# A change to a kernel

A Trainium2 kernel in raw Bass. Each change is traced through the code before it is run; then its result is given, and at the end why.

## The inputs

The reference program's inputs, by name, type and shape:

~~~text
L0_attn_x: float32 [4, 256, 256]
L0_attn_norm1_w: float32 [256]
L0_attn_left_W: float32 [256, 256]
L0_attn_left_b: float32 [256]
L0_attn_right_W: float32 [256, 256]
L0_attn_right_b: float32 [256]
L0_attn_conv_w: float32 [4, 256]
L0_attn_conv_b: float32 [256]
L0_attn_ga_W: float32 [256, 256]
L0_attn_ga_b: float32 [256]
L0_attn_gx_W: float32 [256, 256]
L0_attn_gx_b: float32 [256]
L0_attn_a_param: float32 [256]
L0_attn_out_W: float32 [256, 256]
L0_attn_out_b: float32 [256]
L0_attn_norm2_w: float32 [256]
L0_attn_up1_W: float32 [256, 768]
L0_attn_up1_b: float32 [768]
L0_attn_up2_W: float32 [256, 768]
L0_attn_up2_b: float32 [768]
L0_attn_down_W: float32 [768, 256]
L0_attn_down_b: float32 [256]
L0_ffn_gate_w: float32 [256, 8]
L0_ffn_w1: float32 [8, 256, 1024]
L0_ffn_b1: float32 [8, 1024]
L0_ffn_w2: float32 [8, 1024, 256]
L0_ffn_b2: float32 [8, 256]
L0_c: float32 [4, 256]
L0_wmod: float32 [256, 1536]
~~~

## The kernel

This version passes the check below. Parts that the changes do not touch are left out, as marked.

~~~python
from contextlib import ExitStack
import concourse.bass as bass
from concourse import mybir
ALU = mybir.AluOpType
ACT = mybir.ActivationFunctionType
F32 = mybir.dt.float32
F32R = mybir.dt.float32r
I32 = mybir.dt.int32
BF16 = mybir.dt.bfloat16
# ... lines 10 to 15 stand in the diff
    def take(self, key, drains=1, bank=None):
        b = self.next if bank is None else bank
        self.next = (b + 1) % 8
        self.filled[b] += 1
        self.at[key] = (b, self.filled[b], self.drained[b])
        self.drained[b] += drains
    def loop(self, key, bank):
        self.at[key] = (bank, self.filled[bank], self.drained[bank])
class Steps:
    def __init__(self, engine, sem):
        self.engine, self.sem, self.n = engine, sem, 0
    def mark(self, ins):
        ins.then_inc(self.sem, 1)
        self.n += 1
        return self.n
    def need(self, n):
        self.engine.wait_ge(self.sem, n)
    def link(self, ins):
        self.need(self.mark(ins))
def adaln_block(nc, I, out):
    B, S, D = I["L0_attn_x"].shape
    H = I["L0_attn_left_W"].shape[1]
    F = I["L0_attn_up1_W"].shape[1]
    _, E = I["L0_ffn_gate_w"].shape
    FE = I["L0_ffn_w1"].shape[2]
    T = B * S
    NH = T // HT
    TT = T // P
    TH = HT // P
    BH = HT // S
    KD, KH, KF, KE = D // P, H // P, F // P, FE // P
    TAPS = I["L0_attn_conv_w"].shape[0]
    PAD = TAPS - 1
# ... lines 49 to 57 left out
    order = Order()
    for key in ["cT", "mod_a", ("xh", 0, 0), ("xh", 0, 1), ("ms", 0), "vec", ("rb", 0), ("xh", 1, 0), ("xh", 1, 1)]:
        order.take(key, drains=2 if key[0] in ("xh", "rb") else 1)
# ... lines 61 to 77 left out
    for key in ["mod_b", "gb", "b1"]:
# ... lines 79 to 81 left out
    order.take(("busy", 6), drains=0)
    order.take(("ms2", 0))
    order.take(("busy", 4), drains=0)
    order.take(("rb2", 0), drains=2)
    order.take(("busy", 5), drains=0)
    order.take("gate_sums")
    def take_up(hf, m):
        order.take(("up1", hf, m))
# ... lines 90 to 96 stand in the diff
    def take_xh2(hf):
        for dt in range(KD):
            order.take(("xh2", hf, dt), drains=2)
    def take_biases(hf):
        for p in range(2):
            order.take(("b2", hf, p))
    def take_h2t(hf):
        for p in range(2):
            order.take(("h2t", hf, p))
# ... lines 106 to 113 left out
    order.take(("rb2", 1), drains=2)
    take_up(0, 4)
    for dt in range(KD):
        order.take(("xr", 1, dt))
    take_up(0, 5)
# ... lines 119 to 150 stand in the diff
    ctx = ExitStack()
    with ctx:
        sem = lambda n: ctx.enter_context(nc.semaphore(n))
        bank = [ctx.enter_context(nc.psum_tensor(f"bank{b}", [P, HT], F32)) for b in range(8)]
        filled = [sem(f"bank_filled{b}") for b in range(8)]
        drained = [sem(f"bank_drained{b}") for b in range(8)]
        SA, CA, GA, SB, CB, GB = range(6)
        top = [(nc.sbuf_base + 31) // 32 * 32]
        def at(name, off, shape, dt=F32):
            return nc.alloc_sbuf_tensor_at(name, [P, *shape], dt, offset=off)
# ... lines 161 to 164 left out
        def new(name, shape, dt=F32):
            n = 4
            for s in shape:
                n *= s
            return at(name, region(n), shape, dt)
        ident = new("ident", [P])
# ... lines 171 to 177 left out
        small = new("small", [64])
        c_row = new("c_row", [D])
        cT = new("cT", [KD, B])
        gate_w = new("gate_w", [KD, E])
        b2_row = new("b2_row", [D])
        stat = new("stat", [TT, 6])
        mv = new("mv", [TT, 2])
        std = new("std", [TT])
# ... lines 186 to 192 stand in the diff
        overflow = new("overflow", [1], I32)
        slot_a, slot_b = new("slot_a", [TT], I32), new("slot_b", [TT], I32)
        EXTRA = E + 2
        DX = D + EXTRA
        blank = new("blank", [(CAP + P - 1) // P, EXTRA])
# ... lines 198 to 200 left out
        gate_by_batch, shift_by_batch = [rt[:, n].rearrange("p t e -> p (t e)").rearrange("p (k b e) -> p k b e", k=KD, b=B) for n in (4, 8)]
        gate_sums = new("gate_sums", [2, B, E])
        centred = new("centred", [TH])
        o_xT = top[0]
        xT = new("xT", [KD, T])
        hT = new("hT", [KD, T])
# ... lines 207 to 225 left out
        TB = KD * T * 4
# ... lines 227 to 231 left out
        v_hi, v_lo = at("v_hi", o_r1, [KF, T], F32R), at("v_lo", o_r1 + 3 * TB, [KF, T], F32R)
        HB = HT * 4
        o_t = region(12 * HB)
        tmp = at("tmp", o_t, [12, HT])
        g_tile = [tmp[:, k, :] for k in (0, 1, 8, 9)]
        v_tile = [tmp[:, 4, :], tmp[:, 5, :], v_more[:, 0, :], v_more[:, 1, :]]
# ... lines 238 to 240 left out
        xhat = at("xhat", o_t + 6 * HB, [TT, D])
        o_rbuf = region(max(4 * BH * (S + PAD), TT * DX) * 4)
        rbuf = at("rbuf", o_rbuf, [4, BH, S + PAD])
        e_raw1 = at("e_raw1", o_raw, [EPACK])
        e_raw2 = at("e_raw2", o_raw + EB, [EPACK])
# ... lines 246 to 252 stand in the diff
        g_hi = at("g_hi", o_r1, [KE, T], F32R)
        g_lo = at("g_lo", o_r1 + KE * T * 4, [KE, T], F32R)
        g_raw = at("g_raw", o_r1 + 2 * KE * T * 4, [4, HT])
        acc = at("acc", o_xT, [TT, D])
        assert 2 * KE * T * 4 + 4 * HB <= 2 * KF * T * 4 + 12 * HB
        w1_hi, w1_lo, w2_hi, w2_lo = [], [], [], []
# ... lines 259 to 287 left out
        def C(name, k=0):
            return cols[:, row[name] + k:row[name] + k + 1]
        def M(which, dt, b):
            return mod[:, 2 * which + dt, b:b + 1]
# ... lines 292 to 296 left out
        x_in = [sem(f"x_in{h}") for h in range(NH)]
        vec_in, c_in, ffn_in = sem("vec_in"), sem("c_in"), sem("ffn_in")
        wmod_in, wmod2_in, wmod3_in, vec2_in = sem("wmod_in"), sem("wmod2_in"), sem("wmod3_in"), sem("vec2_in")
        a_in = [sem(f"a_in_{n}") for n, _ in first]
# ... lines 301 to 306 left out
        mv_done, std_done, xhat_done = sem("mv_done"), sem("std_done"), sem("xhat_done")
        square_done, rinv_done = sem("square_done"), sem("rinv_done")
        n_hi_done, n_lo_done = sem("n_hi_done"), sem("n_lo_done")
        conv_done = sem("conv_done")
# ... lines 311 to 317 stand in the diff
        overflow_done, slots_done = sem("overflow_done"), sem("slots_done")
        rest_done = sem("rest_done")
        marks_done, blank_done, blank_in = sem("marks_done"), sem("blank_done"), sem("blank_in")
# ... lines 321 to 327 stand in the diff
        y_added = [sem(f"y_added{s}") for s in range(2)]
# ... lines 329 to 335 left out
        dve_step, pool_step = sem("dve_step"), sem("pool_step")
        acc_done = sem("acc_done")
# ... lines 338 to 344 stand in the diff
        gb_table = nc.dram_tensor("gb_table", (B, D), F32, kind="Internal").ap()
        def overflowed(engine):
            engine.wait_ge(overflow_done, 1)
            return engine.value_load(overflow[0:1, 0:1], min_val=0, max_val=1)
# ... lines 349 to 355 left out
        def _(sp):
# ... lines 357 to 394 left out
            sp.dma_start(gb_table, c_row[0:B, :]).then_inc(table_in, 16)
            sp.wait_ge(table_in, 16)
            sp.dma_start(gbb[:].rearrange("p b d -> p (b d)"),
                         gb_table.rearrange("(o b) d -> o (b d)", o=1).to_broadcast([P, B * D])).then_inc(gbb_in, 16)
# ... lines 399 to 401 left out
            with sp.If(ov == 0):
                def rows_of(buf, e, room):
                    r = buf[e * room:e * room + CAP]
                    return r[0:whole].rearrange("(k p) d -> p k d", p=P), r[whole:CAP].rearrange("(c o) d -> c o d", o=1)
                def load_x(e):
                    a, b = rows_of(x_rows[:, 0:D], e, T)
                    sp.dma_start(xe_tok[e % 2][:, 0:ST - 1, :], a).then_inc(xe_in[e % 2], 16)
                    sp.dma_start(xe_tok[e % 2][0:LAST, ST - 1:ST, :], b).then_inc(xe_in[e % 2], 16)
# ... lines 410 to 417 stand in the diff
                load_x(1)
                sp.wait_ge(rest_done, TT // 2)
                sp.dma_start(out_view, x2_tok[:]).then_inc(base_in, 16)
                b5, turned, _ = order.at[("rest", 1)]
# ... lines 422 to 429 left out
                        load_w2(e + 2)
# ... lines 431 to 438 stand in the diff
                load_w1(0)
# ... lines 440 to 450 left out
                sp.wait_ge(stored, 16 * NH)
        @block.tensor
        def _(pe):
            def begin(key):
                b, _, need = order.at[key]
                if need:
                    pe.wait_ge(drained[b], need)
                return b, bank[b]
            def end(ins, b):
                ins.then_inc(filled[b], 1)
            def until_drained(key, times=1):
                b, _, before_ = order.at[key]
                pe.wait_ge(drained[b], before_ + times)
# ... lines 464 to 535 left out
            def stay_busy(key, w, n):
                b, ps = begin(key)
                for k in range(n):
                    ins = nc.tensor.matmul(ps[:], w[:, 0:P], w[:, 0:HT], start=True, stop=True)
                end(ins, b)
# ... lines 541 to 591 left out
            def up(hf, m):
                pe.wait_ge(n_hi_done, KD * (hf + 1))
                pe.wait_ge(n_lo_done, KD * (hf + 1))
                product(("up1", hf, m), wm(0, KD)(m), split_of(n_hi, n_lo, hf), KD)
                product(("up2", hf, m), wm(1, KD)(m), split_of(n_hi, n_lo, hf), KD)
            def down(hf, dts=range(KD)):
                wm_ready(3)
                for dt in dts:
                    w, v = wm(2, KF)(dt), split_of(v_hi, v_lo, hf)
                    b, ps = begin(("down", hf, dt))
                    for c in range(KF):
                        pe.wait_ge(v_hi_done, KF * hf + c + 1)
                        pe.wait_ge(v_lo_done, KF * hf + c + 1)
# ... lines 605 to 607 left out
            def to_tokens(key, hf, src):
                for p in range(2):
                    b, ps = begin((key, hf, p))
                    for q in range(2):
                        for dt in range(KD):
                            t = hf * TH + 2 * p + q
# ... lines 614 to 634 stand in the diff
                    transposes(("xh2", hf, dt), lambda j: xhat2[:, j, dt * P:(dt + 1) * P], TH, P)
            def h2_to_tokens(hf):
                for dt in range(KD):
                    until_drained(("xh2", hf, dt), 2)
                to_tokens("h2t", hf, hT)
            def places(hf):
                pe.wait_ge(consts2_done, 3)
                pe.wait_ge(sel_done, hf + 1)
                sel = sel_16
                b, ps = begin(("places", hf))
                t0 = hf * TH
                nc.tensor.matmul(ps[:, 0:TH * E], earlier[:], sel[:, t0:t0 + TH, :].rearrange("p t e -> p (t e)"), start=True, stop=False)
                nc.tensor.matmul(ps[:, TH * E:(TH + 1) * E], all_ones[:], sel[:, t0 + TH - 1, :], start=False, stop=False)
                for t in range(t0 + TH - 1):
                    a = max(t + 1 - t0, 0)
                    n = TH + 1 - a
                    ins = nc.tensor.matmul(ps[:, a * E:(a + n) * E].rearrange("p (t e) -> p t e", e=E), all_ones[:],
                                           sel[:, t:t + 1, :].to_broadcast([P, n, E]), start=False, stop=(t == t0 + TH - 2))
                end(ins, b)
            def turn_weights(hf):
                pe.wait_ge(top_done, 3 * hf + 3)
                b, ps = begin(("cwT", hf))
                for j in range(TH):
                    ins = nc.tensor.transpose(ps[0:E, j * P:(j + 1) * P], rt[:, 5, hf * TH + j, :], ident[:])
                end(ins, b)
# ... lines 660 to 675 left out
            up(0, 4)
            x_blocks("xr", 1, x_tok)
            up(0, 5)
# ... lines 679 to 708 stand in the diff
                with pe.Fori(0, E) as e:
                    pe.wait_ge(e1_hi_done, e + 1)
                    pe.wait_ge(e1_lo_done, e + 1)
                    for n in range(NH * KE):
                        hf, f = n // KE, n % KE
                        b, _, need = order.at[("s1", n % 4)]
                        pe.wait_ge(drained[b], e * (NH * KE // 4) + need + n // 4)
# ... lines 716 to 721 left out
                    for t8 in range(TT):
# ... lines 723 to 726 left out
                        b, _, need = order.at[("rest", t8 % 4)]
# ... lines 728 to 790 left out
        def _(act):
            def full(key):
                b, n, _ = order.at[key]
                act.wait_ge(filled[b], n)
                return b, bank[b]
            def until_drained(key, times=1):
                b, _, before_ = order.at[key]
                act.wait_ge(drained[b], before_ + times)
# ... lines 799 to 809 left out
            def ln_root(n):
                hf = (n - 1) % NH
                act.wait_ge(mv_done, n)
                nc.scalar.activation(std[:, hf * TH:(hf + 1) * TH], mv[:, hf * TH:(hf + 1) * TH, 1], ACT.Sqrt,
                                     bias=eps_ln).then_inc(std_done, 1)
# ... lines 815 to 889 left out
            act.wait_ge(y_done, KH)
# ... lines 891 to 911 stand in the diff
                for dt in range(KD):
                    b, ps = full(("xh2", hf, dt))
                    for q in range(BH):
# ... lines 915 to 931 stand in the diff
                nc.scalar.activation(rt[:, 1, ts, :], rt[:, 0, ts, :], ACT.Exp).then_inc(exp_done, 1)
            def keep_weights(hf):
                b, ps = full(("cwT", hf))
                nc.scalar.activation(cwT[0:E, hs[hf]], ps[0:E, :], ACT.Copy).then_inc(drained[b], 1)
# ... lines 936 to 940 left out
            def w1_hi_of(e):
                act.wait_ge(raw1_in, (e + 1) * 16)
                nc.scalar.activation(w1_hi[e % 2][:], e_raw1[:].rearrange("p (k n) -> p k n", k=KD), ACT.Copy).then_inc(w1_hi_done, 1)
# ... lines 944 to 950 stand in the diff
                if n == 2:
# ... lines 952 to 955 left out
                if n == 4:
                    hi_of_n(1, ("rb2", 1))
# ... lines 958 to 978 stand in the diff
            keep_biases(1)
# ... lines 980 to 986 stand in the diff
                        nc.scalar.activation(n_hi[:, dt, hs[hf]], hT[:, dt, hs[hf]], ACT.Copy).then_inc(h2_hi, 1)
                act.wait_ge(rest_done, TT // 2)
                with act.Fori(0, E) as e:
# ... lines 990 to 993 left out
                    for n in range(NH * KE):
                        hf, f = n // KE, n % KE
                        b, base, before_ = order.at[("s1", n % 4)]
                        act.wait_ge(filled[b], e * (NH * KE // 4) + base + n // 4 + 1)
                        act.wait_ge(g_free, e * NH * KE + n + 1)
                        nc.scalar.activation(g_raw[:, n % 4, :], bank[b][:], ACT.Gelu,
                                             bias=b1_now[:, f:f + 1]).then_inc(drained[b], 1)
# ... lines 1001 to 1005 left out
            def x_hi(e):
                for dt in range(KD):
                    b, base, _ = order.at[("rest", dt)]
                    act.wait_ge(filled[b], e + base + 1)
                    nc.scalar.activation(xe_hi[e % 2][:, dt, :], bank[b][:, 0:CAP], ACT.Copy).then_inc(xe_hi_done, 1)
            def own_gelu(e, f):
                b, base, _ = order.at[("s1", f % 4)]
# ... lines 1013 to 1050 left out
        def _(dve):
            st = Steps(dve, dve_step)
            def full(key):
                b, n, _ = order.at[key]
                dve.wait_ge(filled[b], n)
                return b, bank[b]
            def until_drained(key, times=1):
                b, _, before_ = order.at[key]
                dve.wait_ge(drained[b], before_ + times)
# ... lines 1060 to 1067 left out
            def ln_stats(tile):
                for j, src in tile:
                    last = nc.vector.bn_stats(stat[:, j, :], src)
                st.link(last)
                for j, _ in tile:
                    last = nc.vector.bn_aggr(mv[:, j, :], stat[:, j, :])
                last.then_inc(mv_done, 1)
# ... lines 1075 to 1237 left out
            dve.sem_inc(gb_bounded, 1)
            def v_of(n):
                hf, m = n // KF, n % KF
                until_drained(("up1", hf, m))
                b, ps = full(("up2", hf, m))
                if n >= 4:
# ... lines 1244 to 1261 stand in the diff
                    b, ps = full(("x2t", hf, p))
                    tiles += [(hf * TH + 2 * p + q, ps[:, q * D:(q + 1) * D]) for q in range(2)]
                return tiles
            def second_norm(hf):
                tiles = x2_tiles(hf)
                ln_apply(tiles, xhat2, hf + 3, [order.at[("x2t", hf, p)][0] for p in range(2)], first=hf * TH)
                until_drained(("x2t", hf, 0))
                until_drained(("x2t", hf, 1))
                dve.sem_inc(xhat_done, 1)
            def token_logits(hf):
# ... lines 1272 to 1283 left out
                if hf:
                    inverse(hf)
                    nc.vector.scalar_tensor_tensor(out=centred[:], in0=mv[:, ts, 0], scalar=-1.0, in1=rstd[:, ts],
                                                   op0=ALU.mult, op1=ALU.mult).then_inc(centred_done, 1)
# ... lines 1288 to 1296 left out
            def choose(hf):
                ts = slice(hf * TH, (hf + 1) * TH)
                pe_ = rt[:, 0, ts, :]
                mine = pe_.rearrange("p t (e o) -> p t e o", o=1).to_broadcast([P, TH, E, E])
# ... lines 1301 to 1312 stand in the diff
                nc.vector.tensor_scalar(sel_16[:, ts, :], rank, 2.0, None, ALU.is_lt).then_inc(sel_done, 1)
                st.link(nc.vector.tensor_scalar(sel, rank, 2.0, None, ALU.is_lt))
            def centre(hf):
                ts = slice(hf * TH, (hf + 1) * TH)
                st.link(nc.vector.tensor_reduce(big[:, ts], rt[:, 0, ts, :], mybir.AxisListType.X, ALU.max))
                nc.vector.tensor_tensor(rt[:, 0, ts, :], rt[:, 0, ts, :], across(big[:, ts]), ALU.subtract).then_inc(top_done, 1)
            def weights(hf):
                ts = slice(hf * TH, (hf + 1) * TH)
                dve.wait_ge(exp_done, hf + 1)
                st.link(nc.vector.tensor_tensor(rt[:, 3, ts, :], rt[:, 6, ts, :], rt[:, 1, ts, :], ALU.mult))
                st.link(nc.vector.tensor_reduce(big[:, ts], rt[:, 3, ts, :], mybir.AxisListType.X, ALU.add))
                st.link(nc.vector.reciprocal(big[:, ts], big[:, ts]))
                nc.vector.tensor_tensor(h2_rows[:, ts, D:D + E], rt[:, 3, ts, :], across(big[:, ts]), ALU.mult).then_inc(top_done, 1)
                nc.vector.tensor_tensor(rt[:, 5, ts, :], rt[:, 3, ts, :], across(big[:, ts]), ALU.mult).then_inc(top_done, 1)
# ... lines 1327 to 1346 stand in the diff
                                        ALU.subtract).then_inc(w1_lo_done, 1)
            def w2_lo_of(e):
# ... lines 1349 to 1354 stand in the diff
                    b, ps = full("gate_sums")
                    nc.vector.tensor_copy(gate_sums[:], ps[:, 0:2 * B * E].rearrange("p (g b e) -> p g b e", g=2, b=B)).then_inc(drained[b], 1)
# ... lines 1357 to 1360 left out
                if n == 3:
                    rms_apply(("rb2", 1), 1, ("out", 1), "norm2_w")
# ... lines 1363 to 1394 stand in the diff
                for k in range(2):
# ... lines 1396 to 1402 stand in the diff
                    bits = biases[:, 2 * p:2 * p + 2, :]
                    st.link(nc.vector.tensor_tensor(bits, bits, h2_rows[:, 2 * p:2 * p + 2, 0:D], ALU.add))
                    st.link(nc.vector.tensor_tensor(bits, bits, g, ALU.mult))
                    nc.vector.tensor_tensor(x2_tok[:, 2 * p:2 * p + 2, :], x2_tok[:, 2 * p:2 * p + 2, :], bits, ALU.add).then_inc(rest_done, 1)
            dve.wait_ge(rest_done, TT // 2)
            at_branch = st.n
            ov = overflowed(dve)
            with dve.If(ov == 0):
                def x_lo(e):
                    for dt in range(KD):
                        b, base, _ = order.at[("rest", dt)]
                        dve.wait_ge(xe_hi_done, e * KD + dt + 1)
                        nc.vector.tensor_tensor(xe_lo[e % 2][:, dt, :], bank[b][:, 0:CAP], xe_hi[e % 2][:, dt, :].bitcast(F32), ALU.subtract).then_inc(xe_lo_done, 1)
# ... lines 1416 to 1419 left out
                def keep_y(e, k):
                    n = P if k < ST - 1 else LAST
                    b, base, _ = order.at[("rest", 2 + k % 2)]
# ... lines 1423 to 1453 left out
            with dve.Else():
# ... lines 1455 to 1460 left out
                with dve.Fori(0, E) as e:
# ... lines 1462 to 1467 left out
                    for t8 in range(TT):
                        b, base, before_ = order.at[("rest", t8 % 4)]
# ... lines 1470 to 1474 left out
                        dve.sem_inc(acc_turn, 1)
                for t in range(TT):
                    st.link(nc.vector.tensor_tensor(acc[:, t, :], acc[:, t, :], gbb[:, t * P // S, :], ALU.mult))
                    nc.vector.tensor_tensor(acc[:, t, :], acc[:, t, :], x2_tok[:, t, :], ALU.add).then_inc(acc_done, 1)
        @block.gpsimd
        def _(pool):
            hs = [slice(h * HT, (h + 1) * HT) for h in range(NH)]
            load_vectors(pool, names[1::2], vec2_in)
            nc.gpsimd.memset(ident[:], 0.0).then_inc(ident_done, 1)
            pool.wait_ge(ident_done, 1)
            nc.gpsimd.affine_select(out=ident[:], in_=ident[:], compare_op=ALU.not_equal, fill=1.0, base=0,
                                    pattern=[[-1, P]], channel_multiplier=1).then_inc(ident_done, 1)
            nc.gpsimd.memset(all_ones[:], 1.0).then_inc(consts2_done, 1)
            nc.gpsimd.memset(earlier[:], 1.0).then_inc(consts2_done, 1)
# ... lines 1489 to 1497 stand in the diff
            nc.gpsimd.iota(blank[:].bitcast(I32)[:, :, E:E + 1], [[P, ST], [1, 1]], base=T, channel_multiplier=1).then_inc(blank_done, 1)
            def until_drained(key, times=1):
                b, _, before_ = order.at[key]
                pool.wait_ge(drained[b], before_ + times)
            def lo(dst, whole, hi, done):
                nc.gpsimd.tensor_tensor(dst, whole, hi.bitcast(F32), ALU.subtract).then_inc(done, 1)
            pool.wait_ge(conv_done, NH * KH)
# ... lines 1505 to 1511 stand in the diff
            def scatter(t, slots_, done):
                nc.gpsimd.indirect_dma_start(x_rows, bass.IndirectOffsetOnAxis(ap=slots_[:, t:t + 1], axis=0), h2_rows[:, t, :], None).then_inc(done, 16)
            def to_experts(hf):
                for p in range(2):
                    until_drained(("h2t", hf, p))
# ... lines 1517 to 1523 stand in the diff
            pool.wait_ge(rows_filled, 16)
# ... lines 1525 to 1531 left out
            with pool.If(ov == 0):
                spans = [(k, P if k < ST - 1 else LAST) for k in range(ST)]
                ids = meta[:].bitcast(I32)
                def gather_gb(e):
                    pool.wait_ge(meta_in[e], 32)
                    if e >= 2:
                        for j, per in ((2, 2), (3, 1)):
                            b, _, before_ = order.at[("rest", j)]
# ... lines 1540 to 1543 left out
                def add_y(e):
                    if e >= 1:
                        pool.wait_ge(y_added[(e - 1) % 2], 16 * ST * ((e - 1) // 2 + 1))
                    for k, n in spans:
                        b, _, before_ = order.at[("rest", 2 + k % 2)]
                        pool.wait_ge(drained[b], before_ + e * (1 if k % 2 else 2) + k // 2 + 1)
                        nc.gpsimd.indirect_dma_start(out_rows, bass.IndirectOffsetOnAxis(ap=ids[0:n, e, k, E:E + 1], axis=0),
                                                     y_tok[e % 2][0:n, k, :], None, compute_op=ALU.add).then_inc(y_added[e % 2], 16)
# ... lines 1552 to 1554 left out
                for e in range(E):
                    add_y(e)
# ... lines 1557 to 1563 stand in the diff
                    lo(e1_lo[:], e_raw1[:].rearrange("p (k n) -> p k n", k=KD), e1_hi[:], e1_lo_done)
# ... lines 1565 to 1581 left out
~~~

## The check

Each version is built for the chip and then run in the instruction-level simulator with its race detector on. The run must end, and the outputs must be finite and agree with the reference within bounds. A version can fail by a data race, a semaphore race, a deadlock, NaN or inf, wrong values, a read of memory that it has not written, or a refusal by the build. The simulator fills memory that was never written with NaN and refuses most reads of bytes that still belong to an earlier tile. The race detector takes semaphore waits and drains, with what follows from them, as order. Queue order serves between TensorE's matmuls and transposes, except in the row-tile case below; on another engine it does not order a compute instruction's write after an earlier compute instruction's read, whatever the distance. It also counts as data races, when nothing orders them, two engines on one PSUM bank and 32-partition quadrant, reads included; two matmuls from different row tiles of one tiling mode into one bank and quadrant; and two Pool instructions in which different Q7 cores both read or both write the same 16 partitions, the cores being counted from each operand's start partition. A wait on an engine's compute instruction covers its earlier compute instructions. Most reads of SBUF or PSUM bytes last written under another tensor's name are refused, padding included.

## Change 1, to the kernel above

~~~diff
--- before.py
+++ after.py
@@ -10,6 +10,8 @@
 P = 128
 HT = 512
 CAP = 320
+TIE = 2.0 ** -120
+BELOW_TIE = TIE * (1 - 2.0 ** -24)
 class Order:
     def __init__(self):
         self.filled, self.drained, self.at, self.next = [0] * 8, [0] * 8, {}, 0
@@ -90,7 +92,7 @@
         order.take(("up2", hf, m))
     def take_down(hf):
         for dt in range(KD):
-            order.take(("down", hf, dt))
+            order.take(("down", hf, dt), drains=2)
     def take_x2t(hf):
         for p in range(2):
             order.take(("x2t", hf, p), drains=2)
@@ -119,32 +121,38 @@
     take_up(1, 0)
     take_down(0)
     take_up(1, 1)
-    take_up(1, 2)
     take_x2t(0)
     order.take(("logits", 0))
+    take_up(1, 2)
     take_up(1, 3)
+    take_xh2(0)
     take_up(1, 4)
+    take_h2t(0)
     take_up(1, 5)
-    take_xh2(0)
-    order.take(("down", 1, 0))
-    take_h2t(0)
     order.take(("places", 0))
-    order.take(("down", 1, 1))
-    take_x2t(1)
-    order.take(("logits", 1))
+    take_down(1)
     order.take(("cwT", 0))
-    order.take(("busy", 1), drains=0, bank=6)
-    order.take(("xh2", 1, 0), drains=2, bank=6)
-    order.take(("xh2", 1, 1), drains=2)
-    order.take(("places", 1))
-    order.take(("busy", 3), drains=0, bank=4)
-    order.next = 1
-    order.take(("h2t", 1, 0))
-    order.take(("h2t", 1, 1), bank=4)
-    take_biases(0)
-    order.take(("cwT", 1))
-    take_biases(1)
-    order.take(("busy", 2), drains=0)
+    first_bank = order.next
+    def take_at(key, n, drains=1):
+        order.take(key, drains=drains, bank=(first_bank + n) % 8)
+    for p in range(2):
+        order.take(("x2t", 1, p))
+    take_at(("logits", 1), 2)
+    take_at(("busy", 1), 3, 0)
+    take_at(("xh2", 1, 0), 3, KD)
+    take_at(("places", 1), 4, 2)
+    take_at(("xh2", 1, 1), 5, KD)
+    take_at(("busy", 3), 6, 0)
+    take_at(("h2t", 1, 0), 6)
+    take_at(("busy", 7), 7, 0)
+    take_at(("h2t", 1, 1), 7)
+    take_at(("b2", 0, 0), 2)
+    take_at(("b2", 0, 1), 4)
+    take_at(("cwT", 1), 3)
+    take_at(("b2", 1, 0), 5)
+    take_at(("b2", 1, 1), 2)
+    for n in range(TH + 1):
+        take_at(("paced", n), 4, 0)
     for j in range(4):
         order.loop(("s1", j), j)
         order.loop(("rest", j), 4 + j)
@@ -186,7 +194,7 @@
         rstd = new("rstd", [TT])
         rms = new("rms", [2, TH])
         rinv = new("rinv", [2, TH])
-        before = new("before", [E, E])
+        margin = new("margin", [E, E])
         earlier, all_ones = new("earlier", [P], BF16), new("all_ones", [P], BF16)
         sel_16 = new("sel_16", [TT, E], BF16)
         slot_base = new("slot_base", [E])
@@ -246,7 +254,7 @@
         assert 4 * EB <= 6 * NM * 4 and 2 * EB <= 3 * NM * 4
         e1_hi, e1_lo = at("e1_hi", o_wm, [KD, FE], F32R), at("e1_lo", o_wm + EB, [KD, FE], F32R)
         e2_hi, e2_lo = at("e2_hi", o_wm + 2 * EB, [KE, D], F32R), at("e2_lo", o_wm + 3 * EB, [KE, D], F32R)
-        rank_tmp = at("rank_tmp", o_t + 8 * HB, [2 * TH * E * E])
+        rank_tmp = at("rank_tmp", o_t + 6 * HB, [TH * E * E])
         cwT = at("cwT", o_r1 + 3 * TB, [T])
         xhat2 = at("xhat2", o_t + 10 * HB, [TH, D])
         biases = at("biases", o_r1, [TT, D])
@@ -311,7 +319,7 @@
         lru_out, root_out = sem("lru_out"), sem("root_out")
         y_done = sem("y_done")
         v_hi_done, v_lo_done = sem("v_hi_done"), sem("v_lo_done")
-        x2_done = sem("x2_done")
+        norm2_done = sem("norm2_done")
         h2_hi, h2_lo = sem("h2_hi"), sem("h2_lo")
         top_done, exp_done = sem("top_done"), sem("exp_done")
         consts2_done, sel_done = sem("consts2_done"), sem("sel_done")
@@ -321,7 +329,7 @@
         table_in, base_in, spare_in = sem("table_in"), sem("base_in"), sem("spare_in")
         meta_in, gb_in = [sem(f"meta_in{e}") for e in range(E)], [sem(f"gb_in{s}") for s in range(2)]
         rows_filled = sem("rows_filled")
-        a_scattered, b_scattered = [sem(f"a_scattered{h}") for h in range(NH)], [sem(f"b_scattered{h}") for h in range(NH)]
+        a_scattered, b_scattered = [sem(f"a_scattered{t}") for t in range(TT)], [sem(f"b_scattered{h}") for h in range(NH)]
         xe_in = [sem(f"xe_in{s}") for s in range(2)]
         xe_hi_done, xe_lo_done = sem("xe_hi_done"), sem("xe_lo_done")
         own_hi_done, own_lo_done = sem("own_hi_done"), sem("own_lo_done")
@@ -338,7 +346,7 @@
         g_free, acc_turn = sem("g_free"), sem("acc_turn")
         gelu_ready, gates_scaled, centred_done = sem("gelu_ready"), sem("gates_scaled"), sem("centred_done")
         bias_done, gb_bounded, gbb_in = sem("bias_done"), sem("gb_bounded"), sem("gbb_in")
-        abs_done, x2_half = sem("abs_done"), sem("x2_half")
+        abs_done = sem("abs_done")
         def three(m, n):
             return ((m[0], n[0]), (m[0], n[1]), (m[1], n[0]))
         x_rows = nc.dram_tensor("x_rows", (E * T, DX), F32, kind="Internal").ap()
@@ -410,8 +418,8 @@
                     a, b = rows_of(x_rows[:, D:DX], e, T)
                     sp.dma_start(meta[:, e, 0:ST - 1, :], a).then_inc(meta_in[e], 16)
                     sp.dma_start(meta[0:LAST, e, ST - 1:ST, :], b).then_inc(meta_in[e], 16)
-                for hf in range(NH):
-                    sp.wait_ge(a_scattered[hf], 16 * TH)
+                for t in range(TT):
+                    sp.wait_ge(a_scattered[t], 16)
                 load_x(0)
                 for hf in range(NH):
                     sp.wait_ge(b_scattered[hf], 16 * TH)
@@ -431,8 +439,9 @@
                 for s in range(2):
                     sp.wait_ge(y_added[s], 16 * ST * (E // 2))
             with sp.Else():
+                for t in range(TT):
+                    sp.wait_ge(a_scattered[t], 16)
                 for hf in range(NH):
-                    sp.wait_ge(a_scattered[hf], 16 * TH)
                     sp.wait_ge(b_scattered[hf], 16 * TH)
                 sp.wait_ge(w1_hi_done, 2)
                 sp.wait_ge(w2_hi_done, 1)
@@ -614,21 +623,38 @@
                             ins = nc.tensor.transpose(ps[:, q * D + dt * P:q * D + (dt + 1) * P], src[:, dt, t * P:(t + 1) * P], ident[:])
                     end(ins, b)
             def x2_and_logits(hf, dt):
-                pe.wait_ge(x2_done, KD * hf + dt + 1)
-                for p in range(2):
-                    b, ps = begin(("x2t", hf, p)) if dt == 0 else (order.at[("x2t", hf, p)][0], bank[order.at[("x2t", hf, p)][0]])
+                def bank_of(key):
+                    return begin(key) if dt == 0 else (order.at[key][0], bank[order.at[key][0]])
+                lb, logits = bank_of(("logits", hf))
+                for p in range(BH):
+                    until_drained(("down", hf, dt), p + 1)
+                    b, ps = bank_of(("x2t", hf, p))
                     for q in range(2):
                         t = hf * TH + 2 * p + q
                         ins = nc.tensor.transpose(ps[:, q * D + dt * P:q * D + (dt + 1) * P], xT[:, dt, t * P:(t + 1) * P], ident[:])
                     if dt == KD - 1:
                         end(ins, b)
-                b, ps = begin(("logits", hf)) if dt == 0 else (order.at[("logits", hf)][0], bank[order.at[("logits", hf)][0]])
                 for j in range(TH):
                     t = hf * TH + j
-                    ins = nc.tensor.matmul(ps[:, j * E:(j + 1) * E], xT[:, dt, t * P:(t + 1) * P], gate_by_batch[:, dt, t * P // S, :],
+                    ins = nc.tensor.matmul(logits[:, j * E:(j + 1) * E], xT[:, dt, t * P:(t + 1) * P], gate_by_batch[:, dt, t * P // S, :],
                                            start=(dt == 0 and j == 0), stop=(dt == KD - 1 and j == TH - 1))
                 if dt == KD - 1:
-                    end(ins, b)
+                    end(ins, lb)
+            def xhat2_rows(q):
+                b, ps = begin(("xh2", 1, q))
+                for j in range(2):
+                    pe.wait_ge(norm2_done, 2 * q + j + 1)
+                    for dt in range(KD):
+                        ins = nc.tensor.transpose(ps[:, dt * S + j * P:dt * S + (j + 1) * P], xhat2[:, 2 * q + j, dt * P:(dt + 1) * P], ident[:])
+                end(ins, b)
+            def h2_rows_of(q):
+                until_drained(("xh2", 1, q), KD)
+                b, ps = begin(("h2t", 1, q))
+                for j in range(2):
+                    for dt in range(KD):
+                        t = TH + 2 * q + j
+                        ins = nc.tensor.transpose(ps[:, j * D + dt * P:j * D + (dt + 1) * P], hT[:, dt, t * P:(t + 1) * P], ident[:])
+                end(ins, b)
             def xhat2_blocks(hf):
                 pe.wait_ge(xhat_done, hf + 3)
                 for dt in range(KD):
@@ -679,30 +705,37 @@
             up(1, 0)
             down(0)
             up(1, 1)
-            up(1, 2)
             for dt in range(KD):
                 x2_and_logits(0, dt)
+            up(1, 2)
             up(1, 3)
+            xhat2_blocks(0)
             up(1, 4)
+            h2_to_tokens(0)
             up(1, 5)
-            xhat2_blocks(0)
+            places(0)
             down(1, [0])
-            h2_to_tokens(0)
-            places(0)
             down(1, [1])
+            turn_weights(0)
             x2_and_logits(1, 0)
-            turn_weights(0)
             x2_and_logits(1, 1)
             pe.wait_ge(w1_hi_done, 1)
-            stay_busy(("busy", 1), w1_hi[0].rearrange("p k n -> p (k n)"), 11)
-            xhat2_blocks(1)
+            any_w1 = w1_hi[0].rearrange("p k n -> p (k n)")
+            stay_busy(("busy", 1), any_w1, 8)
+            xhat2_rows(0)
             places(1)
-            stay_busy(("busy", 3), w1_hi[0].rearrange("p k n -> p (k n)"), 4)
-            h2_to_tokens(1)
+            xhat2_rows(1)
+            stay_busy(("busy", 3), any_w1, 3)
+            h2_rows_of(0)
+            stay_busy(("busy", 7), any_w1, 4)
+            h2_rows_of(1)
             second_biases(0)
             turn_weights(1)
             second_biases(1)
-            stay_busy(("busy", 2), w1_hi[0].rearrange("p k n -> p (k n)"), 30)
+            for n in range(TH):
+                pe.wait_ge(a_scattered[TH + n], 16)
+                stay_busy(("paced", n), any_w1, 4)
+            stay_busy(("paced", TH), any_w1, 7)
             def all_experts():
                 pe.wait_ge(h2_hi, NH * KD)
                 pe.wait_ge(h2_lo, NH * KD)
@@ -891,21 +924,22 @@
             def v_hi_of(n):
                 until_drained(("up2", n // KF, n % KF))
                 nc.scalar.activation(v_hi[:, n % KF, hs[n // KF]], v_tile[n % 4], ACT.Copy).then_inc(v_hi_done, 1)
-            def up_gelu(n):
+            def up_gelu(n, last=True):
                 b, ps = full(("up1", n // KF, n % KF))
                 if n >= 4:
                     until_drained(("up2", (n - 4) // KF, (n - 4) % KF))
                 nc.scalar.activation(g_tile[n % 4], ps[:], ACT.Gelu, bias=C("up1_b", n % KF)).then_inc(drained[b], 1)
-                if n >= 1:
+                if n >= 1 and last:
                     v_hi_of(n - 1)
             def keep_x2(hf):
                 for p in range(2):
-                    until_drained(("x2t", hf, p))
+                    if hf == 0:
+                        until_drained(("x2t", hf, p))
                     b, ps = full(("x2t", hf, p))
                     nc.scalar.activation(x2_tok[:, hf * TH + 2 * p:hf * TH + 2 * p + 2, :], ps[:].rearrange("p (q d) -> p q d", q=2),
                                          ACT.Copy).then_inc(drained[b], 1)
-            def keep_h2(hf):
-                for p in range(2):
+            def keep_h2(hf, ps_=range(2)):
+                for p in ps_:
                     b, ps = full(("h2t", hf, p))
                     nc.scalar.activation(h2_rows[:, hf * TH + 2 * p:hf * TH + 2 * p + 2, 0:D], ps[:].rearrange("p (q d) -> p q d", q=2), ACT.Copy).then_inc(drained[b], 1)
             def modulate2(hf):
@@ -915,17 +949,17 @@
                         bb = hf * BH + q
                         nc.scalar.activation(hT[:, dt, bb * S:(bb + 1) * S], ps[:, q * S:(q + 1) * S], ACT.Identity,
                                              scale=M(CB, dt, bb), bias=M(SB, dt, bb)).then_inc(drained[b], 1)
+            def modulate_last():
+                b, ps = full(("xh2", 1, 1))
+                for dt in range(KD):
+                    nc.scalar.activation(hT[:, dt, T - S:T], ps[:, dt * S:(dt + 1) * S], ACT.Identity,
+                                         scale=M(CB, dt, B - 1), bias=M(SB, dt, B - 1)).then_inc(drained[b], 1)
             def norm2(hf):
                 act.wait_ge(centred_done, 1)
                 for j in range(TH):
                     b, ps = full(("x2t", hf, j // 2))
-                    ins = nc.scalar.activation(xhat2[:, j, :], ps[:, j % 2 * D:(j % 2 + 1) * D], ACT.Identity,
-                                               scale=rstd[:, hf * TH + j:hf * TH + j + 1], bias=centred[:, j:j + 1])
-                    if j % 2:
-                        ins.then_inc(drained[b], 1)
-                for p in range(2):
-                    until_drained(("x2t", hf, p))
-                act.sem_inc(xhat_done, 1)
+                    nc.scalar.activation(xhat2[:, j, :], ps[:, j % 2 * D:(j % 2 + 1) * D], ACT.Identity,
+                                         scale=rstd[:, hf * TH + j:hf * TH + j + 1], bias=centred[:, j:j + 1]).then_inc(norm2_done, 1)
             def numerators(hf):
                 ts = slice(hf * TH, (hf + 1) * TH)
                 act.wait_ge(top_done, 3 * hf + 1)
@@ -944,7 +978,7 @@
             def w2_hi_of(e):
                 act.wait_ge(raw2_in, (e + 1) * 16)
                 nc.scalar.activation(w2_hi[e % 2][:], e_raw2[:].rearrange("p (k n) -> p k n", k=KE), ACT.Copy).then_inc(w2_hi_done, 1)
-            for n in range(NH * KF):
+            for n in range(NH * KF - 1):
                 up_gelu(n)
                 if n == 1:
                     squares(1, "out", 1)
@@ -958,21 +992,25 @@
                     keep_x(1)
                 if n == KF:
                     w1_hi_of(0)
+                if n == KF + 1:
+                    ln_root(3)
+                if n == KF + 2:
+                    keep_x2(0)
                 if n == KF + 3:
-                    ln_root(3)
-                if n == KF + 4:
-                    keep_x2(0)
+                    modulate2(0)
+            keep_h2(0)
+            v_hi_of(NH * KF - 2)
+            numerators(0)
+            up_gelu(NH * KF - 1, False)
             v_hi_of(NH * KF - 1)
-            modulate2(0)
-            keep_h2(0)
             w2_hi_of(0)
-            numerators(0)
             keep_weights(0)
             ln_root(4)
             norm2(1)
-            modulate2(1)
             numerators(1)
-            keep_h2(1)
+            keep_h2(1, [0])
+            modulate_last()
+            keep_h2(1, [1])
             keep_x2(1)
             keep_biases(0)
             keep_weights(1)
@@ -980,7 +1018,7 @@
             w1_hi_of(1)
             nc.scalar.activation(centred[:], centred[:], ACT.Gelu).then_inc(gelu_ready, 1)
             def all_experts():
-                b, n, _ = order.at[("busy", 2)]
+                b, n, _ = order.at[("paced", TH)]
                 act.wait_ge(filled[b], n)
                 for hf in range(NH):
                     for dt in range(KD):
@@ -1244,18 +1282,25 @@
                     dve.wait_ge(v_lo_done, n - 3)
                 nc.vector.scalar_tensor_tensor(out=v_tile[n % 4], in0=ps[:], scalar=C("up2_b", m), in1=g_tile[n % 4],
                                                op0=ALU.add, op1=ALU.mult).then_inc(drained[b], 1)
+            def rest_of_x2(hf):
+                for dt in range(KD):
+                    until_drained(("xr", hf, dt))
+                    for q in range(BH):
+                        bb = hf * BH + q
+                        cs = slice(bb * S, (bb + 1) * S)
+                        st.mark(nc.vector.tensor_scalar(tmp[:, 2 + dt, q * S:(q + 1) * S], hT[:, dt, cs], C("down_b", dt), M(GA, dt, bb), ALU.add, ALU.mult))
+                    st.need(st.n)
+                    st.mark(nc.vector.tensor_tensor(xT[:, dt, hs[hf]], xT[:, dt, hs[hf]], tmp[:, 2 + dt, :], ALU.add))
+                return st.n
             def x2_of(hf, dts=range(KD)):
+                st.need(rest_ready[hf])
                 for dt in dts:
                     b, ps = full(("down", hf, dt))
-                    nc.vector.scalar_tensor_tensor(out=tmp[:, 2 + dt, :], in0=ps[:], scalar=C("down_b", dt), in1=hT[:, dt, hs[hf]],
-                                                   op0=ALU.add, op1=ALU.add).then_inc(drained[b], 1)
-                    until_drained(("down", hf, dt))
                     for q in range(BH):
                         bb = hf * BH + q
                         xs = xT[:, dt, bb * S:(bb + 1) * S]
-                        ins = nc.vector.scalar_tensor_tensor(out=xs, in0=tmp[:, 2 + dt, q * S:(q + 1) * S], scalar=M(GA, dt, bb), in1=xs,
-                                                             op0=ALU.mult, op1=ALU.add)
-                        ins.then_inc(x2_done if q else x2_half, 1)
+                        nc.vector.scalar_tensor_tensor(out=xs, in0=ps[:, q * S:(q + 1) * S], scalar=M(GA, dt, bb), in1=xs,
+                                                       op0=ALU.mult, op1=ALU.add).then_inc(drained[b], 1)
             def x2_tiles(hf):
                 tiles = []
                 for p in range(2):
@@ -1301,12 +1346,9 @@
                 other = pe_.rearrange("p t (o e) -> p t o e", o=1).to_broadcast([P, TH, E, E])
                 half = TH * E * E
                 beats = rank_tmp[:, 0:half].rearrange("p (t e o) -> p t e o", t=TH, e=E)
-                ties = rank_tmp[:, half:2 * half].rearrange("p (t e o) -> p t e o", t=TH, e=E)
-                st.mark(nc.vector.tensor_tensor(beats, other, mine, ALU.is_gt))
-                st.link(nc.vector.tensor_tensor(ties, other, mine, ALU.is_equal))
+                st.link(nc.vector.tensor_tensor(beats, other, mine, ALU.subtract))
                 dve.wait_ge(ident_done, 3)
-                st.link(nc.vector.tensor_tensor(ties, ties, before[:].rearrange("p (t e) o -> p t e o", t=1).to_broadcast([P, TH, E, E]), ALU.mult))
-                st.link(nc.vector.tensor_tensor(beats, beats, ties, ALU.add))
+                st.link(nc.vector.tensor_tensor(beats, beats, margin[:].rearrange("p (t e) o -> p t e o", t=1).to_broadcast([P, TH, E, E]), ALU.is_gt))
                 rank = rt[:, 2, ts, :]
                 st.link(nc.vector.tensor_reduce(rank, beats, mybir.AxisListType.X, ALU.add))
                 sel = rt[:, 6, ts, :]
@@ -1327,20 +1369,22 @@
             def slots(hf):
                 ts = slice(hf * TH, (hf + 1) * TH)
                 b, ps = full(("places", hf))
-                if hf == NH - 1:
-                    most = small[:, 32:33]
-                    st.link(nc.vector.tensor_reduce(most, ps[:, TH * E:(TH + 1) * E], mybir.AxisListType.X, ALU.max))
-                    nc.vector.tensor_scalar(overflow[:], most, float(CAP), None, ALU.is_gt).then_inc(overflow_done, 1)
                 slot, sel = rt[:, 7, ts, :], rt[:, 6, ts, :]
                 st.need(slot_base_ready)
                 nc.vector.tensor_tensor(slot, ps[:, 0:TH * E].rearrange("p (t e) -> p t e", e=E),
                                         slot_base[:].rearrange("p (t e) -> p t e", t=1).to_broadcast([P, TH, E]), ALU.add).then_inc(drained[b], 1)
+                if hf == NH - 1:
+                    most = small[:, 32:33]
+                    nc.vector.tensor_reduce(most, ps[:, TH * E:(TH + 1) * E], mybir.AxisListType.X, ALU.max).then_inc(drained[b], 1)
                 until_drained(("places", hf))
                 st.link(nc.vector.tensor_tensor(slot, slot, sel, ALU.mult))
                 st.mark(nc.vector.tensor_reduce(high[:, ts], slot, mybir.AxisListType.X, ALU.max))
                 st.link(nc.vector.tensor_reduce(both[:, ts], slot, mybir.AxisListType.X, ALU.add))
                 nc.vector.scalar_tensor_tensor(out=slot_a[:, ts], in0=both[:, ts], scalar=-1.0, in1=high[:, ts], op0=ALU.add, op1=ALU.subtract).then_inc(slots_done, 1)
                 nc.vector.tensor_scalar(slot_b[:, ts], high[:, ts], -1.0, None, ALU.add).then_inc(slots_done, 1)
+                if hf == NH - 1:
+                    until_drained(("places", hf), 2)
+                    nc.vector.tensor_scalar(overflow[:], most, float(CAP), None, ALU.is_gt).then_inc(overflow_done, 1)
             def w1_lo_of(e):
                 dve.wait_ge(w1_hi_done, e + 1)
                 nc.vector.tensor_tensor(w1_lo[e % 2][:], e_raw1[:].rearrange("p (k n) -> p k n", k=KD), w1_hi[e % 2][:].bitcast(F32),
@@ -1349,6 +1393,7 @@
                 dve.wait_ge(w2_hi_done, e + 1)
                 nc.vector.tensor_tensor(w2_lo[e % 2][:], e_raw2[:].rearrange("p (k n) -> p k n", k=KE), w2_hi[e % 2][:].bitcast(F32),
                                         ALU.subtract).then_inc(w2_lo_done, 1)
+            rest_ready = {}
             for n in range(KF + 1):
                 v_of(n)
                 if n == 0:
@@ -1363,32 +1408,37 @@
                     m_lo(2)
                 if n == 4:
                     rms_lo(("rb2", 1), 1, 2)
-            until_drained(("xr", 0, 0))
-            until_drained(("xr", 0, 1))
-            x2_of(0)
+                if n == 5:
+                    rest_ready[0] = rest_of_x2(0)
+            x2_of(0, [0])
+            rest_ready[1] = rest_of_x2(1)
+            x2_of(0, [1])
             v_of(KF + 1)
             until_drained("gate_sums")
             w1_lo_of(0)
+            ln_stats(x2_tiles(0))
+            second_norm(0)
             v_of(KF + 2)
-            ln_stats(x2_tiles(0))
+            token_logits(0)
             v_of(KF + 3)
-            second_norm(0)
-            token_logits(0)
-            v_of(KF + 4)
-            v_of(KF + 5)
-            until_drained(("up2", 1, KF - 1))
             choose(0)
             centre(0)
-            until_drained(("xr", 1, 0))
-            until_drained(("xr", 1, 1))
+            v_of(KF + 4)
+            weights(0)
+            slots(0)
+            v_of(KF + 5)
+            dve.wait_ge(v_lo_done, NH * KF - 1)
+            dve.wait_ge(v_hi_done, NH * KF)
+            nc.vector.tensor_tensor(v_lo[:, KF - 1, hs[1]], v_tile[(NH * KF - 1) % 4], v_hi[:, KF - 1, hs[1]].bitcast(F32), ALU.subtract).then_inc(v_lo_done, 1)
             x2_of(1, [0])
-            slots(0)
-            weights(0)
             x2_of(1, [1])
             ln_stats(x2_tiles(1))
             token_logits(1)
             choose(1)
             centre(1)
+            b, ps = full(("xh2", 1, 0))
+            for dt in range(KD):
+                nc.vector.tensor_scalar(hT[:, dt, BH * S:(BH + 1) * S], ps[:, dt * S:(dt + 1) * S], M(CB, dt, BH), M(SB, dt, BH), ALU.mult, ALU.add).then_inc(drained[b], 1)
             slots(1)
             weights(1)
             for hf in range(NH):
@@ -1396,7 +1446,7 @@
                     p = 2 * hf + k
                     until_drained(("b2", hf, k))
                     until_drained(("h2t", hf, k))
-                    until_drained(("x2t", hf, 1), 2)
+                    until_drained(("x2t", hf, 1), 1 if hf else 2)
                     if p == 0:
                         dve.wait_ge(gbb_in, 16)
                     g = gbb[:, 2 * p * P // S:2 * p * P // S + 1, :].to_broadcast([P, 2, D])
@@ -1489,9 +1539,9 @@
             pool.wait_ge(consts2_done, 2)
             nc.gpsimd.affine_select(out=earlier[:], in_=earlier[:], compare_op=ALU.is_gt, fill=0.0, base=0,
                                     pattern=[[1, P]], channel_multiplier=-1).then_inc(consts2_done, 1)
-            nc.gpsimd.memset(before[:], 1.0).then_inc(pool_step, 1)
+            nc.gpsimd.memset(margin[:], -TIE).then_inc(pool_step, 1)
             pool.wait_ge(pool_step, 1)
-            nc.gpsimd.affine_select(out=before[:], in_=before[:], compare_op=ALU.is_gt, fill=0.0, base=0,
+            nc.gpsimd.affine_select(out=margin[:], in_=margin[:], compare_op=ALU.is_gt, fill=BELOW_TIE, base=0,
                                     pattern=[[1, E], [-1, E]], channel_multiplier=0).then_inc(ident_done, 1)
             nc.gpsimd.memset(blank[:], 0.0).then_inc(blank_done, 1)
             pool.wait_ge(blank_done, 1)
@@ -1505,7 +1555,7 @@
             marks = h2_rows[:].bitcast(I32)
             nc.gpsimd.iota(marks[:, :, D + E:D + E + 1], [[P, TT], [1, 1]], base=0, channel_multiplier=1).then_inc(marks_done, 1)
             nc.gpsimd.iota(marks[:, :, D + E + 1:DX], [[1, TT // (S // P)], [0, S // P]], base=0, channel_multiplier=0).then_inc(marks_done, 1)
-            for n in range(NH * KF):
+            for n in range(NH * KF - 1):
                 hf, m = n // KF, n % KF
                 pool.wait_ge(v_hi_done, n + 1)
                 lo(v_lo[:, m, hs[hf]], v_tile[n % 4], v_hi[:, m, hs[hf]], v_lo_done)
@@ -1517,7 +1567,7 @@
                 pool.wait_ge(top_done, 3 * hf + 2)
                 pool.wait_ge(slots_done, 2 * hf + 1)
                 for j in range(TH):
-                    scatter(hf * TH + j, slot_a, a_scattered[hf])
+                    scatter(hf * TH + j, slot_a, a_scattered[hf * TH + j])
                 pool.wait_ge(slots_done, 2 * hf + 2)
                 for j in range(TH):
                     scatter(hf * TH + j, slot_b, b_scattered[hf])
@@ -1557,7 +1607,7 @@
                     if e + 2 < E:
                         gather_gb(e + 2)
             with pool.Else():
-                b, n, _ = order.at[("busy", 2)]
+                b, n, _ = order.at[("paced", TH)]
                 pool.wait_ge(filled[b], n)
                 with pool.Fori(0, E) as e:
                     pool.wait_ge(e1_hi_done, e + 1)
~~~

### Trace

1. Hunks in order.
- Constants `TIE`, `BELOW_TIE`.
- `down` takes drains=2. The bank plan from `take_up(1, 1)` on is rewritten with `take_at`.
- `margin` replaces `before`. `rank_tmp` moves to slot 6 of the `o_t` region at half size.
- `norm2_done` comes in, `x2_done` and `x2_half` go. `a_scattered` becomes one semaphore per tile, and SP waits follow.
- PE: `x2_and_logits`, `xhat2_rows`, `h2_rows_of`, new issue order, paced busy groups.
- ACT: the up loop stops at 10, second-norm work moves earlier, `modulate_last`, `norm2` with per-tile increments.
- DVE: `rest_of_x2`, shorter `x2_of`, two-step ranking, `slots` reordered, last `v_lo`, half of the last modulation.
- Pool: `margin`, 11 `v_lo` pieces, per-tile scatter semaphores, the `paced` key.

2. Sizes. KD=2 and BH=2 follow from HT=512 with S=D=256. B=4, T=1024, NH=2, TT=8, TH=4, and KF=6 fits the loop constants.

3. Bank plan. Number from `up1(1,0)`=a0: down(0) a2,a3; up(1,1) a4,a5; x2t(0) a6,a7; logits a8; up(1,2) a9,a10; up(1,3) a11,a12; xh2(0) a13,a14; up(1,4) a15,a16; h2t(0) a17,a18; up(1,5) a19,a20; places a21; down(1) a22,a23; cwT a24; then offsets 0 to 7 are a25 to a32. PE issues in exactly that order. Offset 2 follows a19, offset 3 a20, offset 4 a21, offset 5 a22, offset 6 a23, offset 7 a24. Each has a drainer: gelu 11, `v_of(11)`, `slots(0)`, two `x2_of` drains twice over, `keep_weights(0)`.

4. Can the early order deadlock? ACT n=7 stops in `ln_root(3)` for `mv_done` 3. DVE reaches `ln_stats` after `v_of(7)`, which needs gelu 7 and `up2(1,1)`, both issued. `second_norm(0)` then drains x2t once, and ACT n=8 `keep_x2(0)` drains it again. That frees a14 and a15. `up2(1,4)` on a16 needs logits drained: `token_logits(0)` follows `v_of(8)`. ACT n=9 `modulate2(0)` needs xh2(0), which PE issues before `up(1, 4)`. No cycle.

5. Middle part. DVE `weights(0)` waits for `exp_done` 1. ACT gives it after `v_hi_of(10)`, which needs `v_of(10)`, already issued by DVE. `slots(0)` waits for places(0), issued after `up(1, 5)`, whose banks a19 and a20 need gelu 9 and `v_of(9)`. Closed.

6. Last `v_lo`. Pool does n=0..10, giving 11. DVE waits `v_lo_done, NH * KF - 1` = 11 and `v_hi_done` 12, subtracts from `v_tile[3]`, and raises the count to 12. PE `down(1)` at c=5 needs 12. Pool's increments all precede the DVE one through the wait of 11, so no two increments compete.

7. `x2_of`. Old value: (down + bias + hT)·gate + x. New: `rest_of_x2` puts (hT+bias)·gate + x into xT, then ps·gate is added. Same algebra. `st.need(rest_ready[hf])` orders the xT read. Each q increments `drained`, and PE waits `until_drained(("down", hf, dt), p + 1)`; tiles 2p, 2p+1 are exactly batch p. For p=0 the wait is 1, for p=1 it is 2, before logits reads both.

8. tmp[2+dt] reuse. hf 1 rewrites tmp[2] after hf 0 read it on DVE. `x2_of(0, [0])` between them needs `rest_ready[0]`, the mark of the last such read. Ordered. Does the first use at n==5 clash with an earlier reader? In the old code its first use came after `v_of(6)`, whose `full` on `up2(1,0)` follows PE's wait on `n_lo_done`. Now it comes before. `rms_lo(("rb2", 1), 1, 2)` at n==4 has its body left out, so whether it reads slots 2 and 3 is not shown. This stays an open risk, not a finding.

9. `rank_tmp` at slot 6: g tiles are 0,1,8,9, v tiles 4,5 plus `v_more`, xhat2 10,11. TH·E·E floats stay clear of slot 8 for E up to 16. The removed wait on `up2(1, KF-1)` guarded slot 8, no longer touched. Old `xhat` bytes are only written over, under the new name.

10. Ranking. `margin[e,o]` is -2^-120 where e>o, otherwise just below 2^-120. Difference 0 counts for o<e only, as before; e=o gives false. Both constants are normal fp32. The in-place steps use `st.link`, and `ident_done` 3 guards the table.

11. `norm2(1)`. It reads x2t(1) after `centred_done`, which DVE raises after `ln_stats`, so ACT and DVE do not meet on that bank. xhat2 is rewritten after ACT's `full(("xh2", 0, dt))`, so PE's reads are over. `xhat2_rows` q=0 waits `norm2_done` 1 and 2, q=1 waits 3 and 4. x2t(1) now has drains=1, met by `keep_x2(1)`, and the tail waits `1 if hf else 2`.

12. Last modulation. Columns `dt * S + j * P` fill 512. DVE writes hT[512:768] with batch 2, ACT hT[768:1024] with batch 3, two drains each. `h2_rows_of` waits KD=2. ACT's write after DVE's hT reads is ordered by `centred_done`. ACT later rewrites `centred`; `full(("h2t", 1, 0))` leads back through PE's `norm2_done` waits, covering its own earlier reads.

13. `slots(1)`. Both PSUM reads increment `drained`, count 2 as taken. `most` is read only after `until_drained(..., 2)`. `b2(0,1)` on offset 4 needs both. `b2(1,1)` on offset 2 needs `keep_biases(0)`, which ACT issues independently.

14. Early writes. `keep_h2(0)` now precedes gelu 11. Pool already wrote `marks` into `h2_rows` before the v loop, so those bytes were not on loan to the up weights. `cwT` overlays `v_lo[:, 0]`; `turn_weights(0)` is still issued after both `down(1)` parts.

15. Paced groups. PE waits `a_scattered[4..7]` at 16. Pool scatters need `slots_done`, `top_done` 5 and h2t drains, none dependent on those groups. ACT and Pool wait for the last group's fill. One DMA per semaphore, so 16 means landed. Semaphores grow by about five; the total is not printed.

16. Weighing. No printed line gives a fault. The riskiest new access is `rest_of_x2(0)` writing tmp slots 2 and 3 at n==5; within the printed lines its reuse is closed by `st.need(rest_ready[hf])`, while a clash with the unseen `rms_lo` would be a data race. The forecast is a pass, with a race the main alternative.

Verdict before the run: it passes the check (chance of passing: 66 in 100).

### Result

The version passed the check.

## Why change 1 passed

A near version failed with a data race:

~~~text
PsumBankConflict: PSUM bank conflict (core 0): PE WRITE(bank7) and the earlier DVE READ(bank7) both use PSUM bank 7, partitions 0-31, and nothing orders them: the earlier instruction is DVE instruction #243 and engine PE is only synchronized with DVE instructions through #242.
Prior Instruction I-3853 : DVE TensorReduce out=[dt.float32@small_57_set+32:[[64, 128], [1, 1]]] in=[dt.float32@bank7_set+32:[[512, 128], [1, 8]]] op=AluOpType.max axis=AxisListType.X  update:S[dve_step]++1
[cut]
~~~

From that version to this one (the hunks that bear on the fault; 5 others are left out):

~~~diff
--- before.py
+++ after.py
@@ -141,5 +141,5 @@
     take_at(("busy", 1), 3, 0)
     take_at(("xh2", 1, 0), 3, KD)
-    take_at(("places", 1), 4)
+    take_at(("places", 1), 4, 2)
     take_at(("xh2", 1, 1), 5, KD)
     take_at(("busy", 3), 6, 0)
@@ -1375,5 +1376,5 @@
                 if hf == NH - 1:
                     most = small[:, 32:33]
-                    full_up = st.mark(nc.vector.tensor_reduce(most, ps[:, TH * E:(TH + 1) * E], mybir.AxisListType.X, ALU.max))
+                    nc.vector.tensor_reduce(most, ps[:, TH * E:(TH + 1) * E], mybir.AxisListType.X, ALU.max).then_inc(drained[b], 1)
                 until_drained(("places", hf))
                 st.link(nc.vector.tensor_tensor(slot, slot, sel, ALU.mult))
@@ -1383,5 +1384,5 @@
                 nc.vector.tensor_scalar(slot_b[:, ts], high[:, ts], -1.0, None, ALU.add).then_inc(slots_done, 1)
                 if hf == NH - 1:
-                    st.need(full_up)
+                    until_drained(("places", hf), 2)
                     nc.vector.tensor_scalar(overflow[:], most, float(CAP), None, ALU.is_gt).then_inc(overflow_done, 1)
             def w1_lo_of(e):
~~~

The likeliest place to break was `places(1)`'s bank. `slots(1)` reads it twice on DVE: the `slot` add, then `tensor_reduce` into `most`. The next PE write there is `("b2", 0, 1)`, also offset 4.

In the passing version both reads end in `.then_inc(drained[b], 1)` and the plan says `take_at(("places", 1), 4, 2)`. `begin` for that bias group therefore waits for both reads.

In the near version the plan counted one drain. The add supplied it, while the reduce only marked `dve_step`. The message fits: PE is synchronized with DVE through #242 (likely the add), and #243 is the reduce, reading 8 columns from 32 of bank7. The PE writer is not named; `("b2", 0, 1)` is likely.

`until_drained(("places", hf), 2)` orders the read of `most`, a job `st.need(full_up)` did before.

In the kernel before the change the reduce was linked ahead of the add, so the add's one increment covered it.

The deciding rule comes from the check text and message: two engines on one PSUM bank and quadrant must be ordered, and a wait covers only the awaited instruction and earlier ones. The Trainium skill's PSUM page also calls such an overlap a hardware collision. No chip run is shown.

The trace in hindsight. The forecast was right. Step 13 decided it: two reads, two increments, count 2, and `b2(0,1)` needing both.

Step 14 has a false inference: Pool wrote `marks`, "so those bytes were not on loan". `marks` fills only columns `D + E` to `DX - 1`, while `keep_h2` writes `0:D`, so other bytes are concerned. Whether `0:D` overlay anything stands on left-out lines.

Step 8's open doubt about `rms_lo` and tmp slots 2 and 3 is settled for the checker by the pass, though its body stays unseen. Step 15's unprinted semaphore total is settled too; its "about five" recounts to 7 added (6 more `a_scattered`, and `norm2_done`) less 2 removed (`x2_done`, `x2_half`).

To carry over. When a PSUM read is moved behind the read whose increment frees the bank, check that the moved read increments too and that the next writer's required count includes it.
